# First-layer turning of the normalised rows: half-height transposes in pairs over four PSUM banks, done one batch later, with the waits, evacuations and stores moved to match

A Trainium2 kernel in raw Bass, reviewed for correctness before it was run.

## The reference

~~~python
import numpy as np
import jax
import jax.numpy as jnp
def _softmax(x, axis=-1):
    return jax.nn.softmax(x, axis=axis)
def _gelu(x):
    return jax.nn.gelu(x, approximate=True)
def _silu(x):
    return jax.nn.silu(x)
def _sigmoid(x):
    return jax.nn.sigmoid(x)
def _layernorm(x, axis=-1, eps=1e-5):
    m = jnp.mean(x, axis=axis, keepdims=True)
    v = jnp.var(x, axis=axis, keepdims=True)
    return (x - m) / jnp.sqrt(v + eps)
def _scatter_add(tgt, idx, src, axis=0):
    return tgt.at[idx].add(src)
def _segment_sum(src, seg, n):
    return jax.ops.segment_sum(src, seg, n)
kernel_name = 'mk_adj_resnorm_d2_adj_512_899bd4'
def setup_inputs(seed: int = 0):
    np.random.seed(seed)
    _w = jnp.asarray
    def _rec_inputs():
        import jax
        import jax.numpy as jnp
        _gk = jax.random.key(seed)
        x = -0.0003929 + 0.9999 * jax.random.normal(jax.random.fold_in(_gk, 1), (32, 512, 512), jnp.float32)
        _a = jax.random.bernoulli(jax.random.fold_in(_gk, 2), 0.03125, (512, 512))
        _a = jnp.logical_or(_a, jnp.eye(512, dtype=bool))
        _af = _a.astype(jnp.float32)
        _af = _af * jax.random.uniform(jax.random.fold_in(_gk, 3), (512, 512), jnp.float32, 0.05, 1)
        adj = _af
        return x, adj
    x, adj = _rec_inputs()
    def _L0_gnn_setup():
        import jax, jax.numpy as jnp
        import numpy as np
        B, N, D, O = (8, 4096, 512, 512)
        key = jax.random.key(seed)
        k1, k2, k3, k4 = jax.random.split(key, 4)
        x = jax.random.normal(k1, (B, N, D), dtype=jnp.float32)
        adj = jax.random.uniform(k2, (N, N), dtype=jnp.float32)
        weight = jax.random.normal(k3, (D, O), dtype=jnp.float32) * 0.02
        bias = jax.random.normal(k4, (O,), dtype=jnp.float32) * 0.02
        return {'x': x, 'adj': adj, 'weight': weight, 'bias': bias}
    _L0_gnn_all = _L0_gnn_setup()
    _L0_gnn_in = {k: v for k, v in _L0_gnn_all.items() if k in ('weight', 'bias', )}
    del _L0_gnn_all
    def _L1_gnn_setup():
        import jax, jax.numpy as jnp
        import numpy as np
        B, N, D, H = (16, 1025, 512, 8)
        LN_EPS = 1e-05
        def _make_mask(key, n):
            n_proto = n - 1
            adj = jax.random.bernoulli(key, 0.03, (n_proto, n_proto)).astype(jnp.float32)
            adj = jnp.clip(adj + adj.T + jnp.eye(n_proto, dtype=jnp.float32), 0.0, 1.0)
            mask = jnp.zeros((n, n), dtype=jnp.float32)
            mask = mask.at[0, :].set(1.0).at[:, 0].set(1.0)
            mask = mask.at[1:, 1:].set(adj)
            return mask
        key = jax.random.key(seed)
        ks = jax.random.split(key, 7)
        s = 1.0 / np.sqrt(D)
        return {'x': jax.random.normal(ks[0], (B, N, D), dtype=jnp.float32), 'w_qkv': jax.random.uniform(ks[1], (D, 3 * D), dtype=jnp.float32, minval=-s, maxval=s), 'w_proj': jax.random.uniform(ks[2], (D, D), dtype=jnp.float32, minval=-s, maxval=s), 'b_proj': jnp.zeros((D,), dtype=jnp.float32), 'ln_gamma': jnp.ones((D,), dtype=jnp.float32), 'ln_beta': jnp.zeros((D,), dtype=jnp.float32), 'attn_mask': _make_mask(ks[3], N)}
    _L1_gnn_all = _L1_gnn_setup()
    _L1_gnn_in = {k: v for k, v in _L1_gnn_all.items() if k in ('w_qkv', 'w_proj', 'b_proj', 'ln_gamma', 'ln_beta', )}
    del _L1_gnn_all
    return {
        "x": x,
        "adj": adj,
        "L0_gnn_weight": _L0_gnn_in["weight"],
        "L0_gnn_bias": _L0_gnn_in["bias"],
        "L1_gnn_w_qkv": _L1_gnn_in["w_qkv"],
        "L1_gnn_w_proj": _L1_gnn_in["w_proj"],
        "L1_gnn_b_proj": _L1_gnn_in["b_proj"],
        "L1_gnn_ln_gamma": _L1_gnn_in["ln_gamma"],
        "L1_gnn_ln_beta": _L1_gnn_in["ln_beta"],
    }
def reference(x, adj, L0_gnn_weight, L0_gnn_bias, L1_gnn_w_qkv, L1_gnn_w_proj, L1_gnn_b_proj, L1_gnn_ln_gamma, L1_gnn_ln_beta):
    import jax
    import jax.numpy as jnp
    def _L0_gnn_ref(x, adj, weight, bias):
        import jax, jax.numpy as jnp
        import numpy as np
        B, N, D, O = (8, 4096, 512, 512)
        y = jnp.einsum('nm,bmd->bnd', adj, x)
        out = jnp.einsum('bnd,do->bno', y, weight) + bias
        return out
    def _L1_gnn_ref(x, w_qkv, w_proj, b_proj, ln_gamma, ln_beta, attn_mask):
        import jax, jax.numpy as jnp
        import numpy as np
        B, N, D, H = (16, 1025, 512, 8)
        LN_EPS = 1e-05
        def _make_mask(key, n):
            n_proto = n - 1
            adj = jax.random.bernoulli(key, 0.03, (n_proto, n_proto)).astype(jnp.float32)
            adj = jnp.clip(adj + adj.T + jnp.eye(n_proto, dtype=jnp.float32), 0.0, 1.0)
            mask = jnp.zeros((n, n), dtype=jnp.float32)
            mask = mask.at[0, :].set(1.0).at[:, 0].set(1.0)
            mask = mask.at[1:, 1:].set(adj)
            return mask
        b, n, d = x.shape
        hd = d // H
        scale = hd ** (-0.5)
        qkv = (x @ w_qkv).reshape(b, n, 3, H, hd).transpose(2, 0, 3, 1, 4)
        q, k, v = (qkv[0], qkv[1], qkv[2])
        attn = jnp.einsum('bhnd,bhmd->bhnm', q, k) * scale
        attn = jnp.where(attn_mask[None, None] == 0, -jnp.inf, attn)
        attn = jax.nn.softmax(attn, axis=-1)
        o = jnp.einsum('bhnm,bhmd->bhnd', attn, v).transpose(0, 2, 1, 3).reshape(b, n, d)
        o = o @ w_proj + b_proj
        mu = jnp.mean(o, axis=-1, keepdims=True)
        var = jnp.mean(jnp.square(o - mu), axis=-1, keepdims=True)
        ln = (o - mu) * jax.lax.rsqrt(var + LN_EPS) * ln_gamma + ln_beta
        return o + ln
    x = _layernorm(x + _L0_gnn_ref(x, adj, L0_gnn_weight, L0_gnn_bias), axis=-1)
    x = _layernorm(x + _L1_gnn_ref(x, L1_gnn_w_qkv, L1_gnn_w_proj, L1_gnn_b_proj, L1_gnn_ln_gamma, L1_gnn_ln_beta, adj), axis=-1)
    return x
_drawn_inputs = setup_inputs
def setup_inputs(seed=0):
    import zlib
    import numpy as np
    out = dict(_drawn_inputs(seed))
    spreads = {'L1_gnn_b_proj': (0.0, 0.1), 'L1_gnn_ln_gamma': (1.0, 0.2), 'L1_gnn_ln_beta': (0.0, 0.1)}
    factors = {}
    for name, (base, spread) in spreads.items():
        noise = np.random.default_rng([zlib.crc32(name.encode()), seed]).standard_normal(out[name].shape)
        drawn = base * np.exp(spread * noise) if base else spread * noise
        out[name] = jnp.asarray(drawn.astype(out[name].dtype))
    for name, factor in factors.items():
        out[name] = (out[name] * factor).astype(out[name].dtype)
    return out
~~~

## The kernel before

This version passed the check below.

Parts that the change does not touch are left out, as marked.

~~~python
from contextlib import ExitStack
import concourse.bass as bass
from concourse import mybir
F32 = mybir.dt.float32
F32R = mybir.dt.float32r
BF16 = mybir.dt.bfloat16
ALU = mybir.AluOpType
ACT = mybir.ActivationFunctionType
P = 128
EPS = 1e-5
MASKED = -1.0e30
def graph_layers(nc, x, adj, w0, b0, wqkv, wproj, bproj, gamma, beta, out):
    B, N, D = x.shape
    T = N // P
    HEAD = 64
    PAIRS = D // (2 * HEAD)
    SCALE = float(HEAD) ** -0.5
    assert N == 512 and D == 512 and T == 4 and PAIRS == 4
    ub_dram = nc.dram_tensor("u_beta_rows", [B, N, D], F32, kind="Internal").ap()
    uth_dram = nc.dram_tensor("ut_hi", [B, T, P, T, P], F32, kind="Internal").ap()
    utl_dram = nc.dram_tensor("ut_lo", [B, T, P, T, P], F32, kind="Internal").ap()
    def rows(m):
# ... lines 23 to 25 left out
    with ExitStack() as whole:
        def keep(name, shape, dt):
            return whole.enter_context(nc.sbuf_tensor(name, shape, dt))
# ... lines 29 to 33 left out
        ident = whole.enter_context(nc.sbuf_tensor("ident", [P, P], F32, side="right"))
        half_neg = whole.enter_context(nc.sbuf_tensor("half_neg", [P, 1], F32, side="right"))
# ... lines 36 to 38 left out
        xt_loaded = whole.enter_context(nc.semaphore("xt_loaded"))
        psum = [whole.enter_context(nc.psum_tensor(f"bank{i}", [P, 512], F32)) for i in range(8)]
        def load_u_turned(sp, b):
            for j in range(T):
                cols = slice(j * P, (j + 1) * P)
                sp.dma_start(f32(xt_hi[:, :, cols]), uth_dram[b, j]).then_inc(xt_loaded, 16)
                sp.dma_start(f32(xt_lo[:, :, cols]), utl_dram[b, j]).then_inc(xt_loaded, 16)
        with ExitStack() as first:
            def sb(name, shape, dt):
                return first.enter_context(nc.sbuf_tensor(name, shape, dt))
            def sem(name):
                return whole.enter_context(nc.semaphore(name))
# ... lines 51 to 62 left out
            ub = sb("ub", [P, T, D], F32)
            ut_hi = sb("ut_hi_sb", [P, T, N], F32R)
            ut_lo = sb("ut_lo_sb", [P, T, N], F32R)
            stats = sb("stats", [P, T, 6], F32)
            mean_var = sb("mean_var", [P, T, 2], F32)
# ... lines 68 to 83 left out
            W_TILES = 4 * T
            def load_w(sp, g):
                sp.dma_start(w_in[:, g % T, :], w_dram[g // T][:, g % T, :]).then_inc(w_loaded[g % T], 16)
            with nc.Block() as block:
                @block.sync
                def _(sp):
# ... lines 90 to 98 left out
                def _(pool):
                    pool.memset(half_neg[:], -0.5)
                    pool.memset(ident[:], 0.0).then_inc(ident_made, 1)
                    pool.wait_ge(ident_made, 1)
                    pool.affine_select(out=ident[:], in_=ident[:], compare_op=ALU.not_equal, fill=1.0, base=0,
                                       pattern=[[-1, P]], channel_multiplier=1).then_inc(ident_made, 1)
                @block.tensor
                def _(pe):
                    pe.wait_ge(ident_made, 2)
                    pe.wait_ge(adj_loaded, 16)
                    for m in range(T):
                        for n in range(T):
                            last = pe.transpose(psum[m][:, n * P:(n + 1) * P], adj_in[:, n, m * P:(m + 1) * P],
                                                ident[:])
                        last.then_inc(adj_turned, 1)
                @block.scalar
                def _(act):
                    for m in range(T):
                        act.wait_ge(adj_turned, m + 1)
                        act.activation(adjt_hi[:, m, :], psum[m][:], ACT.Copy).then_inc(adjt_hi_made, 1)
                @block.vector
                def _(dve):
                    dve.wait_ge(adj_loaded, 16)
                    dve.tensor_scalar(mask_bias[:], adj_in[:], 0.0, MASKED, ALU.is_equal, ALU.mult)
                    for m in range(T):
                        dve.wait_ge(adjt_hi_made, m + 1)
                        dve.tensor_tensor(adjt_lo[:, m, :], psum[m][:], f32(adjt_hi[:, m, :]), ALU.subtract)\
                            .then_inc(adjt_lo_made, 1)
            w0hi_made = sem("w0hi_made")
# ... lines 128 to 138 left out
            mean_made = sem("mean_made")
            eps_added = sem("eps_added")
            rstd_made = sem("rstd_made")
            shift_made = sem("shift_made")
            u_made = sem("u_made")
            u_turned = sem("u_turned")
            uthi_made = sem("uthi_made")
            utlo_made = sem("utlo_made")
            ub_made = sem("ub_made")
            ub_stored = sem("ub_stored")
            ut_stored = [sem(f"ut_stored{j}") for j in range(T)]
            yz_bank = psum[0:4]
            turn_bank = psum[4:6]
            block = whole.enter_context(nc.Block())
            @block.sync
            def _(sp):
                def store_ut(b, j):
                    cols = slice(j * P, (j + 1) * P)
                    sp.wait_ge(utlo_made, b * 4 + (j + 1))
                    sp.dma_start(uth_dram[b, j], f32(ut_hi[:, :, cols])).then_inc(ut_stored[j], 16)
                    sp.dma_start(utl_dram[b, j], f32(ut_lo[:, :, cols])).then_inc(ut_stored[j], 16)
                def store_ub(b):
                    sp.wait_ge(ub_made, b * 4 + 4)
                    sp.dma_start(rows(ub_dram[b]), ub[:]).then_inc(ub_stored, 16)
                def load_x(b):
                    sp.wait_ge(xb_made, b * 4)
                    sp.dma_start(x_in[:], rows(x[b])).then_inc(x_loaded, 16)
                def more_w(first):
                    for g in range(first, first + T):
                        sp.wait_ge(wlo_made, g - 3)
                        load_w(sp, g)
                def batch(b, first=False, last=False):
                    if not last:
                        load_x(b + 1)
                    if not first:
                        store_ub(b - 1)
                        store_ut(b - 1, 2)
                        store_ut(b - 1, 3)
                    if isinstance(b, int) and b < 2:
                        more_w(4 + 8 * b)
                    if last:
                        sp.wait_ge(yz_done, b * 8 + 4)
                        for j in range(T):
                            sp.wait_ge(ut_stored[j], 32)
                        load_u_turned(sp, 0)
                    store_ut(b, 0)
                    store_ut(b, 1)
                    if isinstance(b, int) and b == 0:
                        more_w(8)
                batch(0, first=True)
                batch(1)
                with sp.Fori(2, B - 1, 1) as b:
                    batch(b)
                batch(B - 1, last=True)
                store_ub(B - 1)
                store_ut(B - 1, 2)
                store_ut(B - 1, 3)
                sp.wait_ge(ub_stored, 16 * B)
                for j in range(T):
                    sp.wait_ge(ut_stored[j], 32 * B)
            @block.gpsimd
            def _(pool):
                def add_beta(b, j, first):
                    pool.wait_ge(u_made, b * 4 + (j + 1))
                    if j == 0 and not first:
                        pool.wait_ge(ub_stored, b * 16)
                    pool.tensor_tensor(ub[:, j, :], u[:, j, :], beta_row[:], ALU.add).then_inc(ub_made, 1)
                def add_b0(b, j):
                    pool.wait_ge(xlo_made, b * 4 + (j + 1))
                    if not (isinstance(b, int) and b == 0):
                        pool.wait_ge(res_made, b * 4 + (j - 3))
                    pool.tensor_tensor(xb[:, j, :], x_in[:, j, :], b0_row[:], ALU.add).then_inc(xb_made, 1)
# ... lines 211 to 222 left out
                pool.wait_ge(rows_loaded, 48)
                batch(0, first=True)
                with pool.Fori(1, B - 1, 1) as b:
                    batch(b)
                batch(B - 1, last=True)
            @block.tensor
            def _(pe):
                def y(b, j, first=False):
                    bank = yz_bank[j]
                    if not first:
                        pe.wait_ge(res_made, b * 4 + (j - 3))
                    n = 0
                    for a, c in ((x_hi, adjt_hi), (x_hi, adjt_lo), (x_lo, adjt_hi)):
                        if j == 0 and c is adjt_hi:
                            pe.wait_ge(xhi_made if a is x_hi else xlo_made, b * 4 + 4)
                        for m in range(T):
                            last = pe.matmul(bank[:], a[:, m, j * P:(j + 1) * P], c[:, m, :],
                                             start=n == 0, stop=n == 11)
                            n += 1
                    last.then_inc(yz_done, 1)
                def z(b, j):
                    bank = yz_bank[j]
                    if isinstance(b, int) and b == 0 and j == 0:
                        pe.wait_ge(w0lo_made, T)
                    for m in range(T):
                        if j == 0:
                            pe.wait_ge(ylo_made, b * 4 + (m + 1))
                        for i, (a, c) in enumerate(((yt_hi, w0_hi), (yt_hi, w0_lo), (yt_lo, w0_hi))):
                            last = pe.matmul(bank[:], a[:, m, j * P:(j + 1) * P], c[:, m, :],
                                             start=m == 0 and i == 0, stop=m == 3 and i == 2)
                    last.then_inc(yz_done, 1)
                def turn(b, j, free=True):
                    pe.wait_ge(u_made, b * 4 + (j + 1))
                    if free:
                        pe.wait_ge(utlo_made, b * 4 + (j - 1))
                    for d in range(T):
                        last = pe.transpose(turn_bank[j % 2][:, d * P:(d + 1) * P], u[:, j, d * P:(d + 1) * P],
                                            ident[:])
                    last.then_inc(u_turned, 1)
                def batch(b, first=False):
                    y(b, 0, first)
                    if not first:
                        turn(b - 1, 2)
                    y(b, 1, first)
                    if not first:
                        turn(b - 1, 3)
                    y(b, 2, first)
                    y(b, 3, first)
                    z(b, 0)
                    z(b, 1)
                    z(b, 2)
                    turn(b, 0, free=not first)
                    z(b, 3)
                    turn(b, 1, free=not first)
                batch(0, first=True)
                with pe.Fori(1, B, 1) as b:
                    batch(b)
            def last_turn(pe, j):
                pe.wait_ge(u_made, (B - 1) * 4 + (j + 1))
                pe.wait_ge(utlo_made, (B - 1) * 4 + (j - 1))
                for d in range(T):
                    last = pe.transpose(turn_bank[j % 2][:, d * P:(d + 1) * P], u[:, j, d * P:(d + 1) * P],
                                        ident[:])
                last.then_inc(u_turned, 1)
            @block.scalar
            def _(act):
                def x_hi_part(b):
                    act.wait_ge(x_loaded, b * 16 + 16)
                    for m in range(T):
                        act.activation(x_hi[:, m, :], x_in[:, m, :], ACT.Copy).then_inc(xhi_made, 1)
                def y_hi_part(b, j):
                    act.wait_ge(yz_done, b * 8 + (j + 1))
                    act.activation(yt_hi[:, j, :], yz_bank[j][:], ACT.Copy).then_inc(yhi_made, 1)
                def normalise(b, j):
                    act.wait_ge(shift_made, b * 4 + (j + 1))
                    act.activation(u[:, j, :], res[:, j % 2, :], ACT.Identity, bias=shift[:, j:j + 1],
                                   scale=rstd[:, j:j + 1]).then_inc(u_made, 1)
                def ut_hi_part(b, j):
                    act.wait_ge(u_turned, b * 4 + (j + 1))
                    if not (isinstance(b, int) and b == 0):
                        act.wait_ge(ut_stored[j], b * 32)
                    act.activation(ut_hi[:, :, j * P:(j + 1) * P],
                                   turn_bank[j % 2][:].rearrange("p (d n) -> p d n", d=T), ACT.Copy)\
                        .then_inc(uthi_made, 1)
                def w0_hi_part():
                    act.wait_ge(w0_loaded, 16)
                    for m in range(T):
                        act.activation(w0_hi[:, m, :], w0_in[:, m, :], ACT.Copy).then_inc(w0hi_made, 1)
                def w_hi_part(b, g):
                    if isinstance(b, int) and b < 2:
                        g += 8 * b
                        act.wait_ge(w_loaded[g % T], 16 * (g // T + 1))
                        act.activation(w_hi[:, g // T, g % T, :], w_in[:, g % T, :], ACT.Copy)\
                            .then_inc(whi_made, 1)
                def batch(b, first=False, last=False):
                    for j in range(T):
                        y_hi_part(b, j)
                        w_hi_part(b, j)
                        if not first and j < 2:
                            ut_hi_part(b - 1, j + 2)
                    if not last:
                        x_hi_part(b + 1)
                    if not first:
                        act.wait_ge(ub_made, b * 4)
                        act.wait_ge(u_turned, b * 4)
                    normalise(b, 0)
                    w_hi_part(b, 4)
                    normalise(b, 1)
                    ut_hi_part(b, 0)
                    w_hi_part(b, 5)
                    normalise(b, 2)
                    ut_hi_part(b, 1)
                    w_hi_part(b, 6)
                    normalise(b, 3)
                    w_hi_part(b, 7)
                x_hi_part(0)
                w0_hi_part()
                batch(0, first=True)
                batch(1)
                with act.Fori(2, B - 1, 1) as b:
                    batch(b)
                batch(B - 1, last=True)
                ut_hi_part(B - 1, 2)
                ut_hi_part(B - 1, 3)
            @block.vector
            def _(dve):
                def x_lo_part(b, m):
                    dve.wait_ge(xhi_made, b * 4 + (m + 1))
                    dve.tensor_tensor(x_lo[:, m, :], x_in[:, m, :], f32(x_hi[:, m, :]), ALU.subtract)\
                        .then_inc(xlo_made, 1)
                def y_lo_part(b, j):
                    dve.wait_ge(yhi_made, b * 4 + (j + 1))
                    dve.tensor_tensor(yt_lo[:, j, :], yz_bank[j][:], f32(yt_hi[:, j, :]), ALU.subtract)\
                        .then_inc(ylo_made, 1)
                def row_stats(b, j, free=True):
                    dve.wait_ge(yz_done, b * 8 + (j + 5))
                    dve.wait_ge(xb_made, b * 4 + (j + 1))
                    if free:
                        dve.wait_ge(u_made, b * 4 + (j - 1))
                    dve.tensor_tensor(res[:, j % 2, :], yz_bank[j][:], xb[:, j, :], ALU.add)\
                        .then_inc(res_made, 1)
                    dve.wait_ge(res_made, b * 4 + (j + 1))
                    dve.bn_stats(stats[:, j, :], res[:, j % 2, :]).then_inc(stats_made, 1)
                    dve.wait_ge(stats_made, 1)
                    dve.wait_ge(stats_made, b * 4 + (j + 1))
                    dve.bn_aggr(mean_var[:, j, :], stats[:, j, :]).then_inc(mean_made, 1)
                    dve.wait_ge(mean_made, b * 4 + (j + 1))
                    dve.tensor_scalar(var_eps[:, j:j + 1], mean_var[:, j, 1:2], EPS, None, ALU.add)\
                        .then_inc(eps_added, 1)
                def row_shift(b, j):
                    dve.wait_ge(rstd_made, b * 4 + (j + 1))
                    dve.tensor_scalar(shift[:, j:j + 1], mean_var[:, j, 0:1], rstd[:, j:j + 1], -1.0,
                                      ALU.mult, ALU.mult).then_inc(shift_made, 1)
                def ut_lo_part(b, j):
                    dve.wait_ge(uthi_made, b * 4 + (j + 1))
                    cols = slice(j * P, (j + 1) * P)
                    dve.tensor_tensor(ut_lo[:, :, cols], turn_bank[j % 2][:].rearrange("p (d n) -> p d n", d=T),
                                      f32(ut_hi[:, :, cols]), ALU.subtract).then_inc(utlo_made, 1)
                def w0_lo_part():
                    for m in range(T):
                        dve.wait_ge(w0hi_made, m + 1)
                        dve.tensor_tensor(w0_lo[:, m, :], w0_in[:, m, :], f32(w0_hi[:, m, :]), ALU.subtract)\
                            .then_inc(w0lo_made, 1)
                def w_lo_part(b, g):
                    if isinstance(b, int) and b < 2:
                        g += 8 * b
                        dve.wait_ge(whi_made, g + 1)
                        dve.tensor_tensor(w_lo[:, g // T, g % T, :], w_in[:, g % T, :],
                                          f32(w_hi[:, g // T, g % T, :]), ALU.subtract).then_inc(wlo_made, 1)
                def batch(b, first=False, last=False):
                    for j in range(T):
                        y_lo_part(b, j)
                        w_lo_part(b, j)
                        if not first and j < 2:
                            ut_lo_part(b - 1, j + 2)
                    if not last:
                        x_lo_part(b + 1, 0)
                        x_lo_part(b + 1, 1)
                    row_stats(b, 0, free=not first)
                    if not last:
                        x_lo_part(b + 1, 2)
                    row_shift(b, 0)
                    row_stats(b, 1, free=not first)
                    if not last:
                        x_lo_part(b + 1, 3)
                    row_shift(b, 1)
                    w_lo_part(b, 4)
                    row_stats(b, 2)
                    ut_lo_part(b, 0)
                    row_shift(b, 2)
                    w_lo_part(b, 5)
                    row_stats(b, 3)
                    ut_lo_part(b, 1)
                    row_shift(b, 3)
                    w_lo_part(b, 6)
                    w_lo_part(b, 7)
                for m in range(T):
                    x_lo_part(0, m)
                w0_lo_part()
                batch(0, first=True)
                batch(1)
                with dve.Fori(2, B - 1, 1) as b:
                    batch(b)
                batch(B - 1, last=True)
                ut_lo_part(B - 1, 2)
                ut_lo_part(B - 1, 3)
        with ExitStack() as second:
            def sb(name, shape, dt):
                return second.enter_context(nc.sbuf_tensor(name, shape, dt))
            def sem(name):
                return second.enter_context(nc.semaphore(name))
            q_hi = sb("q_hi", [P, PAIRS, N], F32R)
            q_lo = sb("q_lo", [P, PAIRS, N], F32R)
            k_hi = sb("k_hi", [P, PAIRS, N], F32R)
            k_lo = sb("k_lo", [P, PAIRS, N], F32R)
            v = sb("v", [P, T, 2 * PAIRS, 2, HEAD], F32R)
            probs = sb("probs", [P, 2, 2, N], F32)
            pt_hi = sb("pt_hi", [P, 2, T, N], F32R)
# ... lines 441 to 454 left out
            shift = sb("o_shift", [P, T, 2], F32)
            s_bank, t_bank, g_bank = (psum[0:2], psum[2:4]), psum[4:6], psum[6:8]
            o_bank = g_bank
            STEPS = PAIRS * T
            STRIP = 32
            l0_res_made, l0_utlo_made, l0_ub_made = res_made, utlo_made, ub_made
            l0_ub_stored, l0_ut_stored = ub_stored, ut_stored
            scores_made = sem("scores_made")
            max_found = sem("max_found")
# ... lines 464 to 497 left out
            O_STEP = [4, 5, 6, 7]
            Z_STEP = [5, 7, 9, 11]
            S_STEP = [8, 11, 12, 13]
            FILL = [20, 12, 16, 0]
            BEFORE = [sum(FILL[:n]) for n in range(T)]
            assert sum(FILL) == 48
            assert S_STEP[-1] + 2 < STEPS
            def rows_of(b, n):
                if isinstance(b, int) and b == B:
                    return probs[:, n // 2, n % 2, :], f32(xt_lo[:, n, :])
                return o[:, n, :], ub[:]
            def row_at(k, steps):
                return steps.index(k) if k in steps else None
            def output_at(b, k, j):
                if j == 1 and k == 5:
                    return None
                if k % T == j or (j == 1 and k == 7):
                    return (b - 1, PAIRS - 1) if k < T else (b, k // T - 1)
                return None
            @block.sync
            def _(sp):
# ... lines 519 to 525 left out
                def finish(b, last=False):
                    for n in range(T - 1):
                        if not last:
                            sp.wait_ge(ub_added, b * 4 + (n - 3))
                            load_ub(b, n + 1)
                    for n in range(0 if last else T - 1, T):
                        sp.wait_ge(y_made, b * 4 + (n - 3))
                        if not last and not (isinstance(b, int) and b == B - 1):
                            load_ub(b + 1, 0)
                        for row in range(n if last else 0, n + 1):
                            store(b, row)
                load_ub(1, 0)
                load_xt(1)
                with sp.Fori(1, B - 1, 1) as b:
                    load_xt(b + 1)
                    finish(b)
# ... lines 542 to 548 left out
            def _(pool):
# ... lines 550 to 572 left out
                def add_z(b, n):
                    pool.wait_ge(gamma_done, b * 4 + (n - 3))
                    pool.wait_ge(ub_added, b * 4 + (n - 3))
                    pool.tensor_tensor(o[:, n, :], o[:, n, :], t[:], ALU.add).then_inc(u_added, 1)
                def batch(b, last_part=True, more=True):
                    for k in range(STEPS):
                        if last_part and row_at(k - 1, S_STEP) is not None:
# ... lines 580 to 601 left out
            def _(pe):
                def scores(b, k):
# ... lines 604 to 607 left out
                    for a in range(2):
                        if not (isinstance(b, int) and b * STEPS + k < 2):
                            pe.wait_ge(max_found, b * 32 + (2 * k + a - 3))
                    for i, (l, r) in enumerate(parts):
                        for a in range(2):
                            h = slice(a * HEAD, (a + 1) * HEAD)
                            last = pe.matmul(s_bank[k % 2][a][:], l[h, pair, n * P:(n + 1) * P], r[h, pair, :],
                                             start=i == 0, stop=i == 2)
                            if i == 2:
                                last.then_inc(scores_made, 1)
                def turn(b, k):
                    for a in range(2):
                        pe.wait_ge(probs_made, b * 32 + (2 * k + a + 1))
                        if not (isinstance(b, int) and b * STEPS + k == 0):
                            pe.wait_ge(ptlo_made, b * 32 + (2 * k + a - 1))
                        for m in range(T):
                            last = pe.transpose(t_bank[a][:, m * P:(m + 1) * P],
                                                probs[:, k % 2, a, m * P:(m + 1) * P], ident[:])
                        last.then_inc(probs_turned, 1)
                def attend_v(b, p, last_part, more):
                    for a in range(2):
# ... lines 629 to 634 left out
                        elif p >= 2 and more:
                            pe.wait_ge(qklo_made, b * 8 + (4 * (p - 2) + a + 11))
                        else:
                            pe.wait_ge(ot_summed, b * 8 + (2 * p + a - 1))
                        for part in (pt_hi, pt_lo):
                            if part is pt_lo:
                                pe.wait_ge(ptlo_made, b * 32 + (8 * p + 7 + a))
                            for m in range(T):
                                w = v[:, m, 2 * p + a, :, :].rearrange("p s d -> p (s d)")
                                last = pe.matmul(o_bank[a][:], w, part[:, a, m, :],
                                                 start=part is pt_hi and m == 0, stop=part is pt_lo and m == T - 1)
                        last.then_inc(pv_done, 1)
                def qk_matmuls(b, first, count, begin=False):
# ... lines 648 to 662 left out
                def v_matmuls(b, first, count):
                    for g in range(first, first + count):
                        n, (m, s) = g // 12, divmod(g % 12, 3)
                        if g % 12 == 0:
                            if n >= 2:
                                pe.wait_ge(vlo_made, b * 4 + (n - 1))
                            elif isinstance(b, int) and b == 0:
                                pe.wait_ge(qklo_made, 7 + n)
                            else:
                                pe.wait_ge(ot_summed, b * 8 + (n - 1))
                        a, c = ((xt_hi, w_hi), (xt_hi, w_lo), (xt_lo, w_hi))[s]
# ... lines 674 to 677 left out
                def project(b, first, count):
                    for g in range(first, first + count):
                        n, (p, s) = g // 12, divmod(g % 12, 3)
                        if g % 12 == 0:
                            if n >= 2:
                                pe.wait_ge(o_made, b * 4 + (n - 5))
                            elif isinstance(b, int) and b == B:
                                pe.wait_ge(ot_summed, b * 8 + (n - 1))
                            else:
                                pe.wait_ge(ot_summed, b * 8 + (n + 1))
                        if n == 0 and s == 0 and p >= PAIRS - 2:
# ... lines 689 to 692 left out
                        if g % 12 == 11:
                            last.then_inc(proj_done, 1)
                def batch(b, last_part=True, more=True):
                    for k in range(STEPS):
                        turn(b, k)
                        if k % 2:
                            for ahead in (k + 2, k + 3):
                                if ahead < STEPS or more:
                                    scores(b, ahead)
                        group, part = divmod(k, T)
                        if group == 0:
                            v_matmuls(b, BEFORE[part], FILL[part])
                        elif group == 1 and last_part:
                            project(b, BEFORE[part], FILL[part])
                        elif group >= 2 and more:
                            qk_matmuls(b + 1, 48 * (group - 2) + BEFORE[part], FILL[part])
                        if part == T - 1:
                            attend_v(b, group, last_part, more)
                qk_matmuls(0, 0, 12, begin=True)
                last_turn(pe, 2)
                qk_matmuls(0, 12, 12, begin=True)
                last_turn(pe, 3)
                qk_matmuls(0, 24, 12, begin=True)
                pe.wait_ge(l0_res_made, 4 * B)
                scores(0, 0)
                scores(0, 1)
                qk_matmuls(0, 36, 24, begin=True)
                scores(0, 2)
                qk_matmuls(0, 60, 36, begin=True)
                pe.wait_ge(l0_utlo_made, 4 * B)
                batch(0, last_part=False)
                with pe.Fori(1, B - 1, 1) as b:
                    batch(b)
                batch(B - 1, more=False)
                project(B, 0, 48)
            @block.scalar
            def _(act):
# ... lines 730 to 735 left out
                def pt_hi_part(b, k):
                    n = k % T
                    for a in range(2):
                        act.wait_ge(probs_turned, b * 32 + (2 * k + a + 1))
                        act.activation(pt_hi[:, a, :, n * P:(n + 1) * P],
                                       t_bank[a][:].rearrange("p (m n) -> p m n", m=T), ACT.Copy)\
                            .then_inc(pthi_made, 1)
                def qk_hi_part(b, i):
                    act.wait_ge(qk_done, b * 8 + (i + 1))
                    act.activation((q_hi, k_hi)[i % 2][:, i // 2, :], g_bank[i % 2][:], ACT.Copy)\
                        .then_inc(qkhi_made, 1)
                def v_hi_part(b, n):
                    act.wait_ge(v_done, b * 4 + (n + 1))
                    act.activation(v[:, n, :, 0, :], g_bank[n % 2][:].rearrange("p (h d) -> p h d", d=HEAD),
                                   ACT.Copy).then_inc(vhi_made, 1)
                def ot_halves(b, p):
                    act.wait_ge(pv_done, b * 8 + (2 * p + 1))
                    if not (isinstance(b, int) and b * PAIRS + p == 0):
                        act.wait_ge(otlo_made, b * 4 + p)
                    act.activation(ot[0:HEAD, :], o_bank[0][HEAD:P, :], ACT.Copy).then_inc(ot_half, 1)
                    act.wait_ge(pv_done, b * 8 + (2 * p + 2))
                    act.activation(ot[HEAD:P, :], o_bank[1][0:HEAD, :], ACT.Copy).then_inc(ot_half, 1)
                def ot_hi_part(b, p):
                    act.wait_ge(ot_summed, b * 8 + (2 * p + 2))
                    if p == 0 and not (isinstance(b, int) and b == 0):
                        act.wait_ge(proj_done, b * 4)
                    act.activation(ot_hi[:, p, :], ot[:], ACT.Copy).then_inc(othi_made, 1)
                def scaled(b, n):
                    act.wait_ge(shift_made[0], b * 4 + (n - 3))
                    if not (isinstance(b, int) and b == 1 and n == 0):
                        act.wait_ge(u_added, b * 4 + (n - 4))
                    act.activation(t[:], o[:, n, :], ACT.Identity, bias=shift[:, n, 0:1],
# ... lines 768 to 772 left out
                def unit_hi(b, k, i, more):
                    if k // T == 0:
                        v_hi_part(b, i)
                    elif k // T >= 2 and more:
                        qk_hi_part(b + 1, (k // T - 2) * 4 + i)
                def batch(b, last_part=True, more=True):
                    for k in range(STEPS):
                        if k % T == 3:
# ... lines 781 to 804 left out
                batch(0, last_part=False)
                with act.Fori(1, B - 1, 1) as b:
                    batch(b)
                batch(B - 1, more=False)
# ... lines 809 to 813 left out
            def _(dve):
# ... lines 815 to 824 left out
                def pt_lo_part(b, k, scores_too):
                    cols = slice(k % T * P, (k % T + 1) * P)
                    for a in range(2):
# ... lines 828 to 830 left out
                        dve.tensor_tensor(pt_lo[:, a, :, cols], t_bank[a][:].rearrange("p (m n) -> p m n", m=T),
                                          f32(pt_hi[:, a, :, cols]), ALU.subtract).then_inc(ptlo_made, 1)
                def qk_lo_part(b, i):
                    dve.wait_ge(qkhi_made, b * 8 + (i + 1))
# ... lines 835 to 837 left out
                def v_lo_part(b, n):
                    dve.wait_ge(vhi_made, b * 4 + (n + 1))
                    dve.tensor_tensor(v[:, n, :, 1, :], g_bank[n % 2][:].rearrange("p (h d) -> p h d", d=HEAD),
                                      f32(v[:, n, :, 0, :]), ALU.subtract).then_inc(vlo_made, 1)
                def ot_sum(b, p):
                    for a in range(2):
# ... lines 844 to 882 left out
                def unit_lo(b, k, i, more):
                    if k // T == 0:
                        v_lo_part(b, i)
                    elif k // T >= 2 and more:
                        qk_lo_part(b + 1, (k // T - 2) * 4 + i)
                def batch(b, last_part=True, more=True):
                    for k in range(STEPS):
                        ahead = k + 2 < STEPS or more
# ... lines 891 to 905 left out
                        if ahead:
                            masked_max(b, k + 2, waited=True)
                        if output_at(b, k, 1) and (last_part or k >= T):
                            ot_lo_part(*output_at(b, k, 1))
# ... lines 910 to 943 left out
_INS = ["x", "adj", "L0_gnn_weight", "L0_gnn_bias", "L1_gnn_w_qkv", "L1_gnn_w_proj", "L1_gnn_b_proj",
        "L1_gnn_ln_gamma", "L1_gnn_ln_beta"]
def kernel(**inputs):
# ... lines 947 to 952 left out
    for name in _INS:
        a = _np.ascontiguousarray(inputs[name])
        arrays[f"in_{name}_dram"] = a
        args.append(nc.dram_tensor(f"in_{name}_dram", a.shape, _mybir.dt.from_np(a.dtype), kind="ExternalInput").ap())
    shape = arrays["in_x_dram"].shape
    out = nc.dram_tensor("out_0_dram", shape, _mybir.dt.float32, kind="ExternalOutput").ap()
# ... lines 959 to 962 left out
~~~

## The change

The first layer must hand `u` to the second layer transposed and split into a high and a low part. Each 128-row transpose becomes two 64-row transposes on the two row halves of the PE array, issued alternately into different banks so that they can overlap. All four row tiles of batch b-1 are turned in one place, after `y(b, 1)`, using banks 4 to 7. The last batch is turned at the start of the second layer with banks 4 and 5 only, because that layer's projections use banks 6 and 7.

~~~diff
--- before.py
+++ after.py
@@ -147,15 +147,32 @@
             ub_made = sem("ub_made")
             ub_stored = sem("ub_stored")
             ut_stored = [sem(f"ut_stored{j}") for j in range(T)]
             yz_bank = psum[0:4]
-            turn_bank = psum[4:6]
+            HALF = P // 2
+            def turn_bank(b, part):
+                return psum[4 + (part % 2 if isinstance(b, int) and b == B - 1 else part)]
+            def turned_part(b, part):
+                return turn_bank(b, part)[:].rearrange("p (j d n) -> p d j n", j=2, d=T)
+            def ut_part(ut, part):
+                two = ut[:].rearrange("p d (r j i n) -> p d r j i n", r=2, j=2, i=2)
+                return two[:, :, part // 2, :, part % 2, :]
+            def turn_two(pe, b, r):
+                for j in range(2):
+                    for d in range(T):
+                        for i in range(2):
+                            h = slice(i * HALF, (i + 1) * HALF)
+                            cols = slice((j * T + d) * HALF, (j * T + d + 1) * HALF)
+                            last = pe.transpose(turn_bank(b, 2 * r + i)[:, cols],
+                                                u[h, 2 * r + j, d * P:(d + 1) * P], ident[h, h])
+                            if j == 1 and d == T - 1:
+                                last.then_inc(u_turned, 1)
             block = whole.enter_context(nc.Block())
             @block.sync
             def _(sp):
                 def store_ut(b, j):
                     cols = slice(j * P, (j + 1) * P)
-                    sp.wait_ge(utlo_made, b * 4 + (j + 1))
+                    sp.wait_ge(utlo_made, b * 4 + (j // 2 * 2 + 2))
                     sp.dma_start(uth_dram[b, j], f32(ut_hi[:, :, cols])).then_inc(ut_stored[j], 16)
                     sp.dma_start(utl_dram[b, j], f32(ut_lo[:, :, cols])).then_inc(ut_stored[j], 16)
                 def store_ub(b):
                     sp.wait_ge(ub_made, b * 4 + 4)
@@ -171,29 +188,27 @@
                     if not last:
                         load_x(b + 1)
                     if not first:
                         store_ub(b - 1)
-                        store_ut(b - 1, 2)
-                        store_ut(b - 1, 3)
+                        for j in range(T):
+                            store_ut(b - 1, j)
                     if isinstance(b, int) and b < 2:
                         more_w(4 + 8 * b)
                     if last:
                         sp.wait_ge(yz_done, b * 8 + 4)
                         for j in range(T):
                             sp.wait_ge(ut_stored[j], 32)
                         load_u_turned(sp, 0)
-                    store_ut(b, 0)
-                    store_ut(b, 1)
                     if isinstance(b, int) and b == 0:
                         more_w(8)
                 batch(0, first=True)
                 batch(1)
                 with sp.Fori(2, B - 1, 1) as b:
                     batch(b)
                 batch(B - 1, last=True)
                 store_ub(B - 1)
-                store_ut(B - 1, 2)
-                store_ut(B - 1, 3)
+                for j in range(T):
+                    store_ut(B - 1, j)
                 sp.wait_ge(ub_stored, 16 * B)
                 for j in range(T):
                     sp.wait_ge(ut_stored[j], 32 * B)
             @block.gpsimd
@@ -235,8 +250,12 @@
                     for a, c in ((x_hi, adjt_hi), (x_hi, adjt_lo), (x_lo, adjt_hi)):
                         if j == 0 and c is adjt_hi:
                             pe.wait_ge(xhi_made if a is x_hi else xlo_made, b * 4 + 4)
                         for m in range(T):
+                            if n == 11 and j == 1 and not first:
+                                pe.wait_ge(u_made, b * 4)
+                                if not (isinstance(b, int) and b == 1):
+                                    pe.wait_ge(utlo_made, b * 4 - 4)
                             last = pe.matmul(bank[:], a[:, m, j * P:(j + 1) * P], c[:, m, :],
                                              start=n == 0, stop=n == 11)
                             n += 1
                     last.then_inc(yz_done, 1)
@@ -250,41 +269,26 @@
                         for i, (a, c) in enumerate(((yt_hi, w0_hi), (yt_hi, w0_lo), (yt_lo, w0_hi))):
                             last = pe.matmul(bank[:], a[:, m, j * P:(j + 1) * P], c[:, m, :],
                                              start=m == 0 and i == 0, stop=m == 3 and i == 2)
                     last.then_inc(yz_done, 1)
-                def turn(b, j, free=True):
-                    pe.wait_ge(u_made, b * 4 + (j + 1))
-                    if free:
-                        pe.wait_ge(utlo_made, b * 4 + (j - 1))
-                    for d in range(T):
-                        last = pe.transpose(turn_bank[j % 2][:, d * P:(d + 1) * P], u[:, j, d * P:(d + 1) * P],
-                                            ident[:])
-                    last.then_inc(u_turned, 1)
                 def batch(b, first=False):
                     y(b, 0, first)
-                    if not first:
-                        turn(b - 1, 2)
                     y(b, 1, first)
                     if not first:
-                        turn(b - 1, 3)
+                        for r in range(2):
+                            turn_two(pe, b - 1, r)
                     y(b, 2, first)
                     y(b, 3, first)
-                    z(b, 0)
-                    z(b, 1)
-                    z(b, 2)
-                    turn(b, 0, free=not first)
-                    z(b, 3)
-                    turn(b, 1, free=not first)
+                    for j in range(T):
+                        z(b, j)
                 batch(0, first=True)
-                with pe.Fori(1, B, 1) as b:
+                batch(1)
+                with pe.Fori(2, B, 1) as b:
                     batch(b)
-            def last_turn(pe, j):
-                pe.wait_ge(u_made, (B - 1) * 4 + (j + 1))
-                pe.wait_ge(utlo_made, (B - 1) * 4 + (j - 1))
-                for d in range(T):
-                    last = pe.transpose(turn_bank[j % 2][:, d * P:(d + 1) * P], u[:, j, d * P:(d + 1) * P],
-                                        ident[:])
-                last.then_inc(u_turned, 1)
+            def last_turn(pe, r):
+                pe.wait_ge(u_made, (B - 1) * 4 + (2 * r + 2))
+                pe.wait_ge(utlo_made, (B - 1) * 4 + 2 * r)
+                turn_two(pe, B - 1, r)
             @block.scalar
             def _(act):
                 def x_hi_part(b):
                     act.wait_ge(x_loaded, b * 16 + 16)
@@ -297,14 +301,13 @@
                     act.wait_ge(shift_made, b * 4 + (j + 1))
                     act.activation(u[:, j, :], res[:, j % 2, :], ACT.Identity, bias=shift[:, j:j + 1],
                                    scale=rstd[:, j:j + 1]).then_inc(u_made, 1)
                 def ut_hi_part(b, j):
-                    act.wait_ge(u_turned, b * 4 + (j + 1))
+                    act.wait_ge(u_turned, b * 4 + (j // 2 * 2 + 2))
                     if not (isinstance(b, int) and b == 0):
-                        act.wait_ge(ut_stored[j], b * 32)
-                    act.activation(ut_hi[:, :, j * P:(j + 1) * P],
-                                   turn_bank[j % 2][:].rearrange("p (d n) -> p d n", d=T), ACT.Copy)\
-                        .then_inc(uthi_made, 1)
+                        for stored in ut_stored[j // 2 * 2:j // 2 * 2 + 2]:
+                            act.wait_ge(stored, b * 32)
+                    act.activation(ut_part(ut_hi, j), turned_part(b, j), ACT.Copy).then_inc(uthi_made, 1)
                 def w0_hi_part():
                     act.wait_ge(w0_loaded, 16)
                     for m in range(T):
                         act.activation(w0_hi[:, m, :], w0_in[:, m, :], ACT.Copy).then_inc(w0hi_made, 1)
@@ -317,22 +320,21 @@
                 def batch(b, first=False, last=False):
                     for j in range(T):
                         y_hi_part(b, j)
                         w_hi_part(b, j)
-                        if not first and j < 2:
-                            ut_hi_part(b - 1, j + 2)
+                        if not first and j == 1:
+                            for turned in range(T):
+                                ut_hi_part(b - 1, turned)
                     if not last:
                         x_hi_part(b + 1)
                     if not first:
                         act.wait_ge(ub_made, b * 4)
                         act.wait_ge(u_turned, b * 4)
                     normalise(b, 0)
                     w_hi_part(b, 4)
                     normalise(b, 1)
-                    ut_hi_part(b, 0)
                     w_hi_part(b, 5)
                     normalise(b, 2)
-                    ut_hi_part(b, 1)
                     w_hi_part(b, 6)
                     normalise(b, 3)
                     w_hi_part(b, 7)
                 x_hi_part(0)
@@ -341,10 +343,10 @@
                 batch(1)
                 with act.Fori(2, B - 1, 1) as b:
                     batch(b)
                 batch(B - 1, last=True)
-                ut_hi_part(B - 1, 2)
-                ut_hi_part(B - 1, 3)
+                for j in range(T):
+                    ut_hi_part(B - 1, j)
             @block.vector
             def _(dve):
                 def x_lo_part(b, m):
                     dve.wait_ge(xhi_made, b * 4 + (m + 1))
@@ -374,11 +376,10 @@
                     dve.tensor_scalar(shift[:, j:j + 1], mean_var[:, j, 0:1], rstd[:, j:j + 1], -1.0,
                                       ALU.mult, ALU.mult).then_inc(shift_made, 1)
                 def ut_lo_part(b, j):
                     dve.wait_ge(uthi_made, b * 4 + (j + 1))
-                    cols = slice(j * P, (j + 1) * P)
-                    dve.tensor_tensor(ut_lo[:, :, cols], turn_bank[j % 2][:].rearrange("p (d n) -> p d n", d=T),
-                                      f32(ut_hi[:, :, cols]), ALU.subtract).then_inc(utlo_made, 1)
+                    dve.tensor_tensor(ut_part(ut_lo, j), turned_part(b, j), f32(ut_part(ut_hi, j)), ALU.subtract)\
+                        .then_inc(utlo_made, 1)
                 def w0_lo_part():
                     for m in range(T):
                         dve.wait_ge(w0hi_made, m + 1)
                         dve.tensor_tensor(w0_lo[:, m, :], w0_in[:, m, :], f32(w0_hi[:, m, :]), ALU.subtract)\
@@ -392,10 +393,11 @@
                 def batch(b, first=False, last=False):
                     for j in range(T):
                         y_lo_part(b, j)
                         w_lo_part(b, j)
-                        if not first and j < 2:
-                            ut_lo_part(b - 1, j + 2)
+                        if not first and j == 1:
+                            for turned in range(T):
+                                ut_lo_part(b - 1, turned)
                     if not last:
                         x_lo_part(b + 1, 0)
                         x_lo_part(b + 1, 1)
                     row_stats(b, 0, free=not first)
@@ -407,13 +409,11 @@
                         x_lo_part(b + 1, 3)
                     row_shift(b, 1)
                     w_lo_part(b, 4)
                     row_stats(b, 2)
-                    ut_lo_part(b, 0)
                     row_shift(b, 2)
                     w_lo_part(b, 5)
                     row_stats(b, 3)
-                    ut_lo_part(b, 1)
                     row_shift(b, 3)
                     w_lo_part(b, 6)
                     w_lo_part(b, 7)
                 for m in range(T):
@@ -423,10 +423,10 @@
                 batch(1)
                 with dve.Fori(2, B - 1, 1) as b:
                     batch(b)
                 batch(B - 1, last=True)
-                ut_lo_part(B - 1, 2)
-                ut_lo_part(B - 1, 3)
+                for j in range(T):
+                    ut_lo_part(B - 1, j)
         with ExitStack() as second:
             def sb(name, shape, dt):
                 return second.enter_context(nc.sbuf_tensor(name, shape, dt))
             def sem(name):
@@ -707,12 +707,12 @@
                         elif group >= 2 and more:
                             qk_matmuls(b + 1, 48 * (group - 2) + BEFORE[part], FILL[part])
                         if part == T - 1:
                             attend_v(b, group, last_part, more)
+                last_turn(pe, 0)
                 qk_matmuls(0, 0, 12, begin=True)
-                last_turn(pe, 2)
                 qk_matmuls(0, 12, 12, begin=True)
-                last_turn(pe, 3)
+                last_turn(pe, 1)
                 qk_matmuls(0, 24, 12, begin=True)
                 pe.wait_ge(l0_res_made, 4 * B)
                 scores(0, 0)
                 scores(0, 1)
~~~

## The check

The check is the build for the chip, then a run in the instruction-level simulator with its race detector on. The run must end, and the outputs must be finite and agree with the reference within bounds. The ways it can end:

A. it passes
B. a data race: two accesses to the same memory (SBUF, PSUM or DRAM) that nothing orders, a PSUM bank conflict among them
C. a semaphore race: a wait that different increments can meet, or an increment or clear that is not ordered with a wait and can change what the wait sees
D. deadlock or hang: instructions wait on each other for ever, whether the build finds the cycle, the simulator stops, or the run times out
E. NaN or inf turns up in an output or on the way
F. wrong values: finite, but they differ from the reference by more than the check allows
G. a read of memory that was never written or still holds another tile's data, or an access out of bounds
H. the build refuses the kernel: no space, an operand or instruction that the hardware rules do not allow, or a check of the builder such as low-precision accumulation
I. the chip stops the program with an error

## The review, before the run

**Indices.** `turn_two` puts tile `2r+j`, half `i`, feature block `d` at columns `(j*T+d)*64` of part `2r+i`.
- The eight 64-column blocks fill all 512 columns, so nothing unwritten is read.
- `turned_part` reads `p (j d n) -> p d j n`.
- `ut_part` writes columns `r*256 + j*128 + i*64 + n`, which is node `(2r+j)*128 + i*64 + n`. This is the old layout.
- `ident[h, h]` is a 64x64 identity on the same start partition as `u[h, ...]`; the output is [128, 64].

**Row halves and banks.** The Trainium skill's PSUM page says different row tiles may not write one bank at once. Here `i` always selects a different bank: 4/5 and 6/7, or 4/5 twice for batch B-1. `scores` already pairs 64-row halves this way.

**Bank choice across engines.** `turn_bank` narrows only for the integer B-1.
- Batch B-2 is symbolic on PE (`Fori(2, B)`) and the integer 30 on ACT and DVE. Both give `4 + part`.
- Batch B-1 is an integer everywhere.

**Bank reuse.**
- In batch b, the wait before matmul 11 of `y(b, 1)` asks `utlo_made >= 4b-4`, so all parts of b-2 are evacuated. DVE waits on `uthi_made` first, so ACT's reads are covered too.
- Batch 1 skips this wait, and nothing has used the banks by then.
- `last_turn(0)` waits for 4(B-1), which covers B-2. It now precedes `qk_matmuls(0, 0, 12)`, so it also guards bank 6 and later bank 7.
- `last_turn(1)` waits for 4(B-1)+2 before reusing banks 4 and 5.
- Phase two's `t_bank` is behind `l0_utlo_made, 4 * B`.

**u.** The transposes follow `u_made >= 4b`. `normalise(b, 0)` waits `u_turned >= 4b` and `ub_made >= 4b`.

**Counts.** `u_turned` rises twice per r, four times per batch. ACT waits for +2 or +4, so both halves of a pair are done. `uthi_made` and `utlo_made` rise four times per batch; ACT and DVE do b-1 inside batch b, and B-1 after the loop.

**Stores.** A tile needs two parts, and `store_ut` waits for `j // 2 * 2 + 2`. Before overwriting, `ut_hi_part` waits on both stores of the pair at 32 per earlier batch. `ut_lo` follows through `uthi_made`. Batch b's stores cannot be issued until batch b-1's have landed, so the `ut_stored` thresholds are unambiguous.

**Deadlock.**
- `y(b, 1)` now needs `normalise(b-1, 3)`, which depends on `z(b-1, 3)` and `xb`, both independent of `y(b, ...)`.
- ACT does `y_hi(b, 1)` and then four parts; PE does `y(b, 1)` and then four parts. The orders agree.
- SP's `more_w(8)` runs in batch 0, so w tiles 8 and 9 are available before DVE reaches batch 1's ut parts. `more_w(12)` waits on stores that need only those.
- At the end, ACT waits for `last_turn(1)` before any second-layer evacuation. PE reaches `last_turn(1)` after two projections in separate banks. Unit 2, which must reuse bank 6, comes after it.

**Second-layer aliasing.** ACT and DVE finish all ut parts before their second-layer code. SP waits for all stores. Every feature row of `ut_hi` and `ut_lo` also held tiles 2 and 3, which were already late before this change. Old guards on that memory should therefore hold, though their lines are not shown.

**Operand shapes.** The evacuations now have three free dimensions (4, 2, 64). The skill's DVE scalar-operand page gives `tensor_tensor` three 3-D patterns. The partition count is encoded separately, so this fits exactly.

**Numerics.** The transposes and the hi/lo split keep the same arithmetic.

**Least trusted place.** The handover around `last_turn(0)` and `last_turn(1)`: banks 6 and 7 pass from the transposes to the projections, and memory is reused under guards partly out of view. The visible waits close the PSUM side.

Chances: A 84%, B 5%, C 1%, D 3%, E 1%, F 2%, G 1%, H 3%, I 0%.

Forecast: A

## The result

The version passed the check. It also gave the right result on a Trainium2 chip.

## Why

The version passed the check and gave the right result on the chip. No run with a part left out is shown, so the broken variants below are read from the code and marked not run.

**Row halves and banks.** `turn_two` alternates `i` between partitions 0-63 and 64-127. The PSUM page of the Trainium skill says that different row tiles may not write one bank at once. The output goes to `turn_bank(b, 2 * r + i)`, so `i` always selects a different bank, and this still holds after narrowing to `part % 2`. Indexing the bank by `r` alone would have put both halves in one bank (not run).

**Agreement on the bank.** PE turns batches 1 to B-2 inside `pe.Fori(2, B, 1)` with a symbolic index, so it uses `4 + part`. ACT and DVE reach B-2 with the integer 30, which also gives `4 + part`. For B-1 all three pass the integer, so all use banks 4 and 5. Had one engine reached B-1 with a symbolic index, it would have used banks 6 and 7 for parts 2 and 3, where the first projections land (not run).

**Reuse of the banks.** Before matmul 11 of `y(b, 1)`, PE waits on `pe.wait_ge(utlo_made, b * 4 - 4)`, which covers every part up to batch b-2. DVE waits on `uthi_made` before each part, so ACT's read is covered too. In batch 1 no wait is needed, because banks 4 to 7 had no earlier user. At the handover, `last_turn(0)` waits for `(B - 1) * 4`. It now stands before the first `qk_matmuls`, so bank 6 is free when that unit writes it. `last_turn(1)` waits for two more parts before it writes banks 4 and 5 again.

**Parts that cross tiles.** One part now writes 64 columns of each of two tiles. `store_ut` therefore waits for `j // 2 * 2 + 2`, both parts of the pair. `ut_hi_part` waits on both semaphores of `ut_stored[j // 2 * 2:j // 2 * 2 + 2]`. Keeping the old `j + 1` would have let tile 0 be stored with its second half not yet written for that batch. Keeping only `ut_stored[j]` would have let part 0 overwrite tile 1 while its store was still reading (both not run).

**Layout.** `turn_two` writes columns `(j * T + d) * HALF`, and `turned_part` reads them as `(j d n)`. `ut_part` puts them at node `(2r+j)*128 + i*64 + n`, which is the old layout, so the addresses of the stores and of the second layer's loads need no change.

**No cycle.** In batch b, `y(b, 1)` waits for `u_made` at `b * 4`. The last of those increments is `normalise(b-1, 3)`, which stands in ACT's batch b-1, ahead of `y_hi_part(b, 0)`. It depends on `z(b-1, 3)`, which stands before `y(b, 0)` on PE. On SP, `more_w(8)` stays in batch 0, so weight tiles 8 and 9 are on their way before DVE reaches the parts of batch 0 in its own batch 1.

**Not settled.** Several second-layer guards on reused memory are in lines left out. Only the pass and the right result on the chip speak for them. No time is shown, so whether the paired transposes are faster is open.

## On a chip

A simulator pass leaves open whether transposes on the two row halves overlap in the array. The code keeps the halves in separate banks, and the run on the chip gave the right result. This rests on the code and on the tensor engine page of the Trainium skill ("TensorE: Matmul & The Clock Gate").

## The review in hindsight

The forecast was right. Two steps decided it. One was the check that PE, ACT and DVE use the same bank for B-2, where PE's index is symbolic and theirs is an integer, and for B-1, where all three are integers. The other was the observation that a part now spans two tiles, so the store waits and the overwrite waits both had to become pair-wide; the review found both changed.

The PSUM side of the handover named as least trusted was closed with numbers: `4(B-1)` at `last_turn(0)` and two more at `last_turn(1)`. The review also traced `more_w(8)` on SP, one way for the moved stores to cause a deadlock.

Its argument on second-layer memory, "Old guards on that memory should therefore hold", was an inference about lines left out. It said so, and the pass bears it out.

## What to carry to other kernels

When a unit of work is cut along a new line, so that one part touches two of the old tiles, recount every wait that was indexed by the old tile: the store's wait for data, and the writer's wait before overwriting. When a helper picks a bank by testing for an integer loop index, list for each engine which trips are integers and which are symbolic, and compare the banks. For matmuls on different row tiles of the array, check that each concurrent pair writes different PSUM banks, or different 32-partition quadrants of one bank.
